# A change to a kernel

A Trainium2 kernel in raw Bass. Each change is traced through the code before it is run; then its result is given, and at the end why.

## The inputs

The reference program's inputs, by name, type and shape:

~~~text
x: float32 [32, 128, 128]
ctx_1024: float32 [32, 128, 128]
mask_BxS2_if1: int32 [32, 128]
L0_attn_W_in: float32 [128, 512]
L0_attn_conv_w: float32 [256, 1, 4]
L0_attn_conv_b: float32 [256]
L0_attn_W_x: float32 [256, 96]
L0_attn_W_dt: float32 [64, 256]
L0_attn_b_dt: float32 [256]
L0_attn_W_out: float32 [256, 128]
L0_attn_A_log: float32 [256, 16]
L0_attn_D: float32 [256]
L0_xattn_Wq: float32 [128, 128]
L0_xattn_Wk: float32 [128, 128]
L0_xattn_Wv: float32 [128, 128]
L0_xattn_Wo: float32 [128, 128]
L0_xattn_bo: float32 [128]
L0_ffn_gate_w: float32 [8, 128]
L0_ffn_w1: float32 [8, 512, 128]
L0_ffn_w2: float32 [8, 128, 512]
L0_ffn_w3: float32 [8, 512, 128]
~~~

## The kernel

This version passes the check below. Parts that the changes do not touch are left out, as marked.

~~~python
import concourse.bass as bass
from concourse import mybir
from contextlib import ExitStack
F32 = mybir.dt.float32
BF16 = mybir.dt.bfloat16
I32 = mybir.dt.int32
U32 = mybir.dt.uint32
ALU = mybir.AluOpType
ACT = mybir.ActivationFunctionType
AX = mybir.AxisListType
P = 128
B, L, D = 32, 128, 128
S = 4
G = B // S
# ... lines 15 to 17 left out
E, F = 8, 512
# ... lines 19 to 26 left out
def build(nc, a, out):
    ctx = ExitStack()
    with ctx:
# ... lines 30 to 110 left out
        rdenT = sb("rdenT", [P, 2, L])
# ... lines 112 to 130 left out
        base = sb("base", [P, E])
# ... lines 132 to 171 left out
        fstats = pT[:, 1, 0, 0:2 * S * 6].rearrange("p (b s k) -> p b s k", b=2, k=6)
        fmv = pT[:, 1, 1, 0:2 * S * 2].rearrange("p (b s k) -> p b s k", b=2, k=2)
        frstd = pT[:, 1, 2, 0:2 * S].rearrange("p (b s) -> p b s", b=2)
        flnv = pT[:, 1, 3, 0:S]
        fin = (x1, x1b)
        bank = [ctx.enter_context(nc.psum_tensor(f"bank{i}", [P, 512], F32)) for i in (0, 1, 2, 3)]
        y_ps = ctx.enter_context(nc.psum_tensor("y_ps", [P, 2, 512], F32))
        bank = [b[:, :] for b in bank] + [y_ps[:, 0], y_ps[:, 1]]
        bank += [ctx.enter_context(nc.psum_tensor(f"bank{i}", [P, 512], F32))[:, :] for i in (6, 7)]
        xg = nc.dram_tensor("xg", (E * STRIDE + P, ROW), F32, kind="Internal").ap()
        y2 = nc.dram_tensor("y2", (2 * B * L + (NT + 1) * P, D), F32, kind="Internal").ap()
        y2r = y2[0:2 * B * L, :].rearrange("(g s t k) d -> g t s (k d)", s=S, t=L, k=2)
        names = """passed w_load w_later w13_load w2_load pool_const dve_const act_const
        x_load0 x_load1 x_load2 ctx_load mask_load xT_ps xT_sb conv_ps conv_sb res_ps res_sb u_sb sres_sb sres_direct
# ... lines 186 to 192 stand in the diff
        yk_load0 yk_load1 yk_load2 yk_load3 acc_s f_stat f_var f_log f_rstd fin_sb fin_rest fin_store0 fin_store1""".split()
        s = {n: sem(n) for n in names}
        xr = a["x"].rearrange("(g s) t d -> g t s d", s=S)
        cr = a["ctx_1024"].rearrange("(g s) t d -> g t s d", s=S)
        mr = a["mask"].rearrange("(g t) -> g t", t=T)
        outr = out.rearrange("(g s) t d -> g t s d", s=S)
        block = ctx.enter_context(nc.Block())
        W_LOADS, W_LATER = [], []
        def load(dst, src):
            W_LOADS.append((dst, src))
        def load_later(dst, src):
            W_LATER.append((dst, src))
        load(w_in[:, :], a["W_in"])
        load(conv_taps, a["conv_w"].partition_broadcast(P))
# ... lines 207 to 223 left out
        def early(eng, which):
            for n in which.split():
# ... lines 226 to 228 left out
        def at(eng, name, count):
            if count > 0:
                eng.wait_ge(s[name], count)
        def parts(m):
            return (m - 1 if m else None), (m + 1 if m + 1 < G else None), (m + 2 if m + 2 < G else None)
# ... lines 234 to 236 left out
        def _(sp):
# ... lines 238 to 247 left out
            for g in range(G - 1):
                at(sp, "cT_ps", g + 1)
                sp.dma_start(cn[:, :, :], cr[g + 1]).then_inc(s["ctx_load"], 16)
                at(sp, "pad_sb", g + 1)
                sp.dma_start(mask_b[:, :], mr[g + 1].partition_broadcast(P)).then_inc(s["mask_load"], 16)
                if g + 3 < G:
                    at(sp, "o_ps", 2 * g + 2)
                    sp.dma_start(xn[g % 3], xr[g + 3]).then_inc(s[f"x_load{g % 3}"], 16)
            at(sp, "y_sum", 17 * G)
            at(sp, "k_sb", G)
            sp.dma_start(w1[:, :, :], a["w1T"]).then_inc(s["w13_load"], 16)
            at(sp, "q_sb", 2 * G)
            at(sp, "o_ps", 2 * G)
            sp.dma_start(w3[:, :, :], a["w3T"]).then_inc(s["w13_load"], 16)
            at(sp, "pv_ps", S * G)
            at(sp, "pT_ps", 16 * G)
# ... lines 264 to 270 left out
            sp.wait_ge(s["scat"], G * 2 * S * 16)
# ... lines 272 to 301 left out
            with sp.Fori(0, G // 4 - 1) as it:
# ... lines 303 to 305 left out
            for b in range(4):
                store(G - 4 + b, b % 2)
            for b in range(2):
                sp.wait_ge(s[f"fin_store{b}"], 16 + 16 * (G // 2))
        @block.gpsimd
        def _(pool):
# ... lines 312 to 318 left out
            link(g_.affine_select(out=ident[:, :], in_=ident[:, :], compare_op=ALU.not_equal, fill=1.0, base=0,
                                  pattern=[[-1, P]], channel_multiplier=1))
            link(g_.memset(causal[:, :], 0.0))
            link(g_.affine_select(out=causal[:, :], in_=causal[:, :], compare_op=ALU.is_ge, fill=NEG, base=0,
                                  pattern=[[-1, L]], channel_multiplier=1))
            link(g_.memset(ones_b[:, :], 1.0))
            link(g_.affine_select(out=tri[:, :], in_=ones_b[:, :], compare_op=ALU.is_gt, fill=0.0, base=0,
                                  pattern=[[1, P]], channel_multiplier=-1))
            link(g_.memset(zrow[:, :], 0.0))
            link(g_.iota(zrow[:, D:D + 1], pattern=[[1, 1]], base=2 * B * L, channel_multiplier=1, allow_small_or_imprecise_dtypes=True))
# ... lines 329 to 333 left out
            link(g_.iota(iota8[:, :], pattern=[[1, E]], base=0, channel_multiplier=0, allow_small_or_imprecise_dtypes=True))
            link(g_.iota(base[:, :], pattern=[[STRIDE, E]], base=0, channel_multiplier=0, allow_small_or_imprecise_dtypes=True))
            link(g_.iota(erow[:, :], pattern=[[STRIDE, E]], base=0, channel_multiplier=0, allow_small_or_imprecise_dtypes=True))
            link(g_.iota(x2_all[:, :, D], pattern=[[2 * L, B]], base=0, channel_multiplier=2, allow_small_or_imprecise_dtypes=True))
            link(g_.iota(k128[:, :], pattern=[[P, B]], base=0, channel_multiplier=0, allow_small_or_imprecise_dtypes=True))
            link(g_.iota(jrow[:, :], pattern=[[1, NT + 8]], base=0, channel_multiplier=0, allow_small_or_imprecise_dtypes=True))
            link(g_.memset(v_block[:, :, :, :], 0.0))
            def step_size(m):
                at(pool, "softp", m + 1)
                at(pool, "a_ps", 2 * NST * m)
                g_.tensor_tensor(delta[:, :, :], zpos[:, :, :], zabs[:, :, :], ALU.add).then_inc(s["delta_sb"], 1)
                at(pool, "delta_sb", m + 1)
                g_.tensor_tensor(du[:, :, :], delta[:, :, :], u[:, m % 2], ALU.mult).then_inc(s["du_sb"], 1)
                at(pool, "du_sb", m + 1)
                for h in range(2):
                    last = g_.memset(delta[:, h, :].rearrange("p (s t) -> p s t", s=S)[:, :, 0:1], RESET)
                last.then_inc(s["delta_set"], 1)
            def times_b(m, n):
                at(pool, "du_sb", m + 1)
                at(pool, "b_sb", NST * m + n + 1)
                if n < 3:
                    at(pool, "s_ps", 16 * m)
                    at(pool, "h_sb", 2 * NST * m)
                else:
                    at(pool, "h_sb", 2 * (NST * m + n - 3) + 2)
                g_.tensor_tensor(bu[:, n % 3], du[:, :, :], b_row[:, n % 3, :].unsqueeze(1).broadcast_to((P, 2, T)), ALU.mult).then_inc(s["bu_sb"], 1)
# ... lines 360 to 366 stand in the diff
                at(pool, "mask_load", 16 * g + 16)
                g_.tensor_scalar(pad[:, :], mask_b[:, :], 0.0, NEG, ALU.is_equal, ALU.mult).then_inc(s["pad_sb"], 1)
                at(pool, "pad_sb", g + 1)
                at(pool, "s_ps", 16 * g)
                g_.tensor_tensor(mbias[:, :, :], pad[:, :].rearrange("p (s t) -> p s t", s=S),
                                 causal[:, :].unsqueeze(1).broadcast_to((P, S, L)), ALU.add).then_inc(s["mask_sb"], 1)
            def add_k(g):
                at(pool, "rotk_sb", 2 * g + 2)
                at(pool, "k_heads_sb", 4 * g)
                g_.tensor_tensor(qk[:, 1, :], rotk[:, 0, :], rotk[:, 1, :], ALU.add).then_inc(s["k_sb"], 1)
            def add_bo(g):
                at(pool, "x1_sb", S * g + S)
                at(pool, "wo_ps", 2 * g)
                g_.tensor_tensor(x1b[:, :, :], x1[:, :, :], bo_b[:, :].unsqueeze(1).broadcast_to((P, S, D)), ALU.add).then_inc(s["x1b_sb"], 1)
            def scatter(w):
                at(pool, "pos_sb", w + 1)
                at(pool, "row_sb", w + 1)
                for t in range(S):
                    for k in range(2):
                        pool.indirect_dma_start(xg[:, :], bass.IndirectOffsetOnAxis(ap=pos[:, t, k:k + 1], axis=0),
                                                x2_all[:, w * S + t, :], None).then_inc(s["scat"], 16)
            b_low(0, 0)
            for n in range(3):
                times_b(0, n)
            for m in range(G):
                w, e, c = parts(m)
                for n in range(NST):
                    if n + 3 < NST:
                        times_b(m, n + 3)
                    if n == 6 and e is not None:
                        b_low(e, 10)
                if m == 0:
# ... lines 399 to 406 stand in the diff
                    step_size(e)
# ... lines 408 to 413 stand in the diff
                    pool.wait_ge(s["y_sb"], 1 + it * 8 + b + 1)
                    plain(pool)
                    pool.indirect_dma_start(y2[:, :], bass.IndirectOffsetOnAxis(ap=dest[:, b:b + 1], axis=0),
                                            ys[:, b % 4, :], None).then_inc(s[f"y_out{b % 4}"], 16)
            with pool.Fori(0, G // 2) as it:
                for b in range(2):
                    pool.wait_ge(s["f_rstd"], 2 * it + b + 1)
                    plain(pool)
                    pool.wait_ge(s[f"fin_store{b}"], 16 + it * 16)
                    plain(pool)
                    for t in range(S // 2, S):
                        g_.tensor_scalar(fin[b][:, t, :], acc[b][:, t, :], fmv[:, b, t, 0:1], frstd[:, b, t:t + 1],
                                         ALU.subtract, ALU.mult).then_inc(s["fin_rest"], 1)
        @block.scalar
        def _(act):
# ... lines 429 to 483 left out
            def decay(m, n, h):
                if n == 0:
                    at(act, "delta_set", m + 1)
                    at(act, "p_sb", 16 * m)
                elif n == 1:
                    at(act, ("pT_sb", "pTd_sb")[h], 8 * m)
# ... lines 490 to 514 left out
            def exps(g, t, k):
                if t >= 2:
                    at(act, "pT_ps", 16 * g + 4 * (t - 2) + 2 * k + 2)
                    at(act, "rden_sb", S * g + t - 1)
                for h in range(8 * k, 8 * k + 8):
                    c, j = divmod(h, 4)
                    if j == 0:
                        at(act, "s_neg", 16 * g + 4 * t + c + 1)
                    last = A(prob[:, t % 2, c, j, :], bank[2 + c][:, j * L:(j + 1) * L], ACT.Exp, bias=nmax[:, t % 2, h:h + 1],
                             accum_out=den[:, t % 2, h:h + 1])
                    if j == 3:
                        last.then_inc(s["p_sb"], 1)
            def pT_out(g, t, c):
                at(act, "pT_ps", 16 * g + 4 * t + c + 1)
                at(act, "pv_ps", S * g + t)
                A(pT_half[c // 2][:, 0], bank[6].rearrange("p (j q) -> p j q", j=4), ACT.Copy).then_inc(s["pT_sb"], 1)
            def widen(g, t):
                at(act, "rden_sb", S * g + t + 1)
                A(rden_wide[:, t % 2, :].rearrange("p (h d) -> p h d", h=H), rden[:, t % 2, :].unsqueeze(2).broadcast_to((P, H, HD)),
                  ACT.Copy).then_inc(s["rden_wide_sb"], 1)
            def rdenT_out(g, t):
                at(act, "rdenT_ps", S * g + t + 1)
                A(rdenT[:, t % 2], bank[(t + 1) % 2][:, 2 * P:3 * P], ACT.Copy).then_inc(s["rdenT_sb"], 1)
# ... lines 538 to 540 left out
            def logits_out(w):
                at(act, "lg_ps", w + 1)
                A(lg_all[:, S * w:S * w + S, :], bank[1][:, 0:S * E].rearrange("p (s e) -> p s e", s=S), ACT.Copy).then_inc(s["lg_sb"], 1)
# ... lines 544 to 573 left out
            for m in range(G):
                w, e, c = parts(m)
                for n in range(NST):
                    if 1 <= n and n + 1 < NST:
                        decay(m, n + 1, 0)
                    if w is not None:
# ... lines 580 to 583 left out
                    if e is not None:
# ... lines 585 to 590 left out
                    if c is not None:
# ... lines 592 to 603 left out
                    if w is not None and n == 1:
                        ln_scale2(w)
                    if e is not None:
# ... lines 607 to 617 left out
                if c is not None:
                    silus(c)
                own_k(g, 2)
                ln_scale1(g, 0)
                own_k(g, 3)
                ln_scale1(g, 1)
                own_k(g, 0)
                x1_in(g, 0)
                own_k(g, 1)
                v_out(g)
                x1_in(g, 1)
                if e is not None:
                    b_out(e, 0)
                    b_out(e, 1)
# ... lines 632 to 639 stand in the diff
                            decay(e, 0, 0)
                        widen(g, t)
                        if e is not None:
                            decay(e, 0, 1)
                    if t + 1 < S:
                        exps(g, t + 1, 0)
                    pT_out(g, t, 2)
                    if t + 1 < S:
                        exps(g, t + 1, 1)
                if e is not None:
                    decay(e, 1, 0)
                rdenT_out(g, S - 1)
                if e is not None:
                    decay(e, 1, 1)
# ... lines 654 to 680 left out
            with act.Fori(0, G // 2) as it:
# ... lines 682 to 689 left out
        def _(dve):
            v_ = nc.vector
            TT = v_.tensor_tensor
# ... lines 693 to 695 left out
            v_.tensor_reduce(out=hot[:, :], in_=ident[:, :].rearrange("p (h d) -> p h d", h=H), axis=AX.X, op=ALU.add).then_inc(s["dve_const"], 1)
            v_.tensor_reduce(out=sel32[:, :], in_=ident[0:96, 0:96].rearrange("p (r j) -> p j r", r=3), axis=AX.X, op=ALU.add).then_inc(s["dve_const"], 1)
            dve.wait_ge(s["dve_const"], 3)
            v_.tensor_reduce(out=own[:, :], in_=hot[:, :].rearrange("p (c j) -> p j c", c=4), axis=AX.X, op=ALU.add).then_inc(s["dve_const"], 1)
            dve.wait_ge(s["w_load"], 16 * NW)
            TT(w_conv[:, :, :], conv_taps, w_in[:, 0:DIN].unsqueeze(1).broadcast_to((P, KCONV, DIN)), ALU.mult).then_inc(s["dve_const"], 1)
# ... lines 702 to 708 left out
            def first_step_size():
                at(dve, "softp", 1)
                TT(delta[:, :, :], zpos[:, :, :], zabs[:, :, :], ALU.add).then_inc(s["delta_sb"], 1)
                at(dve, "delta_sb", 1)
                TT(du[:, :, :], delta[:, :, :], u[:, 0], ALU.mult).then_inc(s["du_sb"], 1)
# ... lines 714 to 717 left out
            def bc_residue(m, b):
                at(dve, "bc_hi", m + 1)
                TT(bc_rest, bank[b][0:96, :], bc3[:, m % 2, :], ALU.subtract).then_inc(s["bc_res1"], 1)
            def states(m, n, h):
                at(dve, "a_ps", 2 * (NST * m + n) + h + 1)
                at(dve, "bu_sb", NST * m + n + 1)
                if n == 2:
                    at(dve, "pv_ps", S * m)
                v_.tensor_tensor_scan(hst[:, n % 3, h, :], bank[(6 if n else 4) + h], bu[:, n % 3, h, :], 0.0, ALU.mult, ALU.add).then_inc(s["h_sb"], 1)
            def times_c(m, n):
# ... lines 728 to 730 left out
                TT(hc[:, n % 3], hst[:, n % 3], bank[2].unsqueeze(1).broadcast_to((P, 2, T)), ALU.mult).then_inc(s["hc_sb"], 1)
            def times_last_c(m, h):
# ... lines 733 to 735 left out
                TT(hc[:, (NST - 1) % 3, h], hst[:, (NST - 1) % 3, h], bank[2], ALU.mult).then_inc(s["hc_sb"], 1)
# ... lines 737 to 744 left out
            def rope_k(g, i, b):
                at(dve, "k_ps", 2 * g + i + 1)
                at(dve, "k_sb", g)
                TT(rotk[:, i, :].rearrange("p (s t) -> p s t", s=S), bank[b].rearrange("p (s t) -> p s t", s=S),
                   rope[:, 2 + i, :].unsqueeze(1).broadcast_to((P, S, L)), ALU.mult).then_inc(s["rotk_sb"], 1)
            def gated(g, h):
                at(dve, "y_sum", 17 * g + 15 + h + 1)
                TT(sres[:, g % 3, h], y_ps[:, h], sres[:, g % 3, h], ALU.mult).then_inc(s["yg_sb"], 1)
# ... lines 753 to 770 left out
            def rope_q(g, r):
                for i in range(2):
                    at(dve, "q_ps", 4 * g + 2 * r + i + 1)
                    TT(rotq[:, i, toks[r]].rearrange("p (s t) -> p s t", s=2), bank[4 + 2 * r + i][:, 0:2 * L].rearrange("p (s t) -> p s t", s=2),
                       rope[:, i, :].unsqueeze(1).broadcast_to((P, 2, L)), ALU.mult).then_inc(s["rotq_sb"], 1)
            def add_q(g, r):
                at(dve, "rotq_sb", 4 * g + 2 * r + 2)
                TT(qk[:, 0, toks[r]], rotq[:, 0, toks[r]], rotq[:, 1, toks[r]], ALU.add).then_inc(s["q_sb"], 1)
            def maxima(g, t, k):
                for c in (2 * k, 2 * k + 1):
                    at(dve, "s_ps", 16 * g + 4 * t + c + 1)
                    v_.tensor_reduce(out=nmax[:, t % 2, 4 * c:4 * c + 4], in_=bank[2 + c].rearrange("p (j m) -> p j m", j=4), axis=AX.X,
                                     op=ALU.max, negate=True).then_inc(s["s_neg"], 1)
            def inverses(g, t):
                at(dve, "p_sb", 16 * g + 4 * t + 4)
                v_.reciprocal(rden[:, t % 2, :], den[:, t % 2, :]).then_inc(s["rden_sb"], 1)
            def widen(g, t):
                at(dve, "rden_sb", S * g + t + 1)
                TT(rden_wide[:, t % 2, :].rearrange("p (h d) -> p h d", h=H), rden[:, t % 2, :].unsqueeze(2).broadcast_to((P, H, HD)),
                   one_col[:, :].unsqueeze(2).broadcast_to((P, H, HD)), ALU.mult).then_inc(s["rden_wide_sb"], 1)
            def pT_out(g, t, c):
                at(dve, "pT_ps", 16 * g + 4 * t + c + 1)
# ... lines 793 to 800 stand in the diff
                for t in ts:
                    end = v_.bn_stats(stats2[:, t, :], bank[1 if t == S - 1 else 3][:, t * D:(t + 1) * D])
                end.then_inc(s["ln2_stat"], 1)
            def second_spread(w):
                at(dve, "ln2_stat", 2 * w + 2)
                for t in range(S):
                    end = v_.bn_aggr(mv2[:, t, :], stats2[:, t, :])
                end.then_inc(s["ln2_var"], 1)
            def second_norm(w):
                at(dve, "ln2_rstd", w + 1)
                for t in range(S):
                    v_.tensor_scalar(x2_all[:, w * S + t, 0:D], bank[1 if t == S - 1 else 3][:, t * D:(t + 1) * D], mv2[:, t, 0:1],
                                     rstd2[:, t:t + 1], ALU.subtract, ALU.mult).then_inc(s["x2_sb"], 1)
            LINKS = 8
            def step(w, c, ins):
                ins.then_inc(s["route"], 1)
            def best(w):
                at(dve, "lg_sb", w + 1)
                for t in range(S):
                    end = v_.max(m8_all[:, w * S + t, :], lg_all[:, w * S + t, :])
                step(w, 1, end)
            def which(w):
                at(dve, "route", LINKS * w + 1)
                for t in range(S):
                    end = v_.max_index(i8[:, t, :], m8_all[:, w * S + t, :], lg_all[:, w * S + t, :])
                step(w, 2, end)
            def cast(w):
                at(dve, "route", LINKS * w + 2)
                step(w, 3, v_.tensor_copy(idxf[:, :, :], i8[:, :, 0:2]))
            def mark(w):
                b = slice(w * S, w * S + S)
                at(dve, "route", LINKS * w + 3)
                step(w, 4, TT(oh_all[:, b, :, :], iota8[:, :].unsqueeze(1).unsqueeze(1).broadcast_to((P, S, 2, E)),
# ... lines 834 to 846 stand in the diff
                step(w, 8, v_.tensor_reduce(out=posf[:, :, :], in_=prk[:, :, :, :], axis=AX.X, op=ALU.add))
            def spots_out(w):
                at(dve, "route", LINKS * w + 8)
                at(dve, "scat", w * 2 * S * 16)
                v_.tensor_copy(pos[:, :, :], posf[:, :, :]).then_inc(s["pos_sb"], 1)
            bc_residue(0, 0)
            first_step_size()
            states(0, 0, 0)
            states(0, 0, 1)
            at(dve, "w_later", 16 * NL)
            for m in range(G):
                w, e, c = parts(m)
# ... lines 859 to 877 stand in the diff
                            second_stats(w, range(S - 1, S))
# ... lines 879 to 892 stand in the diff
                        c_in(0, 1)
                    if m == 0 and n in (5, 7):
                        rope_k(0, (n - 5) // 2, 1)
                times_last_c(g, 0)
                times_last_c(g, 1)
                gated(g, 0)
                gated(g, 1)
                for r in range(2):
                    first_stats(g, r)
# ... lines 902 to 909 stand in the diff
                add_q(g, 1)
                if e is not None:
# ... lines 912 to 917 stand in the diff
                        rope_k(e, 0, 0)
# ... lines 919 to 927 stand in the diff
                        maxima(g, t + 1, 1)
                    elif e is not None:
                        states(e, 0, 0)
                    pT_out(g, t, 3)
                if e is not None:
                    states(e, 0, 1)
# ... lines 934 to 939 stand in the diff
            second_norm(w)
            best(w)
            which(w)
            cast(w)
            mark(w)
            ranked(w)
            spots(w)
            spot_sum(w)
            spots_out(w)
            v_.tensor_copy(tail_i[:, :], base[:, :]).then_inc(s["tail"], 1)
            k = [0]
            def tlink(ins):
                k[0] += 1
# ... lines 953 to 955 left out
            tlink(TT(cnt[:, :], base[:, :], erow[:, :], ALU.subtract))
            tlink(TT(full[:, :, :], cnt[:, :].unsqueeze(2).broadcast_to((P, E, B)), k128[:, :].unsqueeze(1).broadcast_to((P, E, B)), ALU.is_gt))
            tlink(v_.tensor_reduce(out=ntile[:, :], in_=full[:, :, :], axis=AX.X, op=ALU.add))
            tlink(v_.tensor_tensor_scan(cum[:, :], ones8[:, :], ntile[:, :], 0.0, ALU.mult, ALU.add))
            tlink(TT(ind[:, :, :], jrow[:, :].unsqueeze(2).broadcast_to((P, N2, E)), cum[:, :].unsqueeze(1).broadcast_to((P, N2, E)), ALU.is_ge))
            tlink(v_.tensor_reduce(out=t_e[:, :], in_=ind[:, :, :], axis=AX.X, op=ALU.add))
            tlink(v_.tensor_scalar(jump[:, :], ntile[:, :], float(-P), float(STRIDE), ALU.mult, ALU.add))
            tlink(TT(wsum[:, :, :], ind[:, :, :], jump[:, :].unsqueeze(1).broadcast_to((P, N2, E)), ALU.mult))
            tlink(v_.tensor_reduce(out=t_row[:, :], in_=wsum[:, :, :], axis=AX.X, op=ALU.add))
            tlink(v_.tensor_scalar(j128[:, :], jrow[:, :], float(P), None, ALU.mult))
            tlink(TT(t_row[:, :], t_row[:, :], j128[:, :], ALU.add))
# ... lines 967 to 970 left out
            def gate(j, b):
                dve.wait_ge(s["up_ps"], 1 + 2 * j + 2)
                dve.wait_ge(s["silu_sb"], j + 1)
                TT(gg[:, b, :], sl[:, b, :], bank[2 + b], ALU.mult).then_inc(s["gate_sb"], 1)
            def destinations(j, load, turn, slot):
# ... lines 976 to 978 left out
                v_.scalar_tensor_tensor(place[:, slot:slot + 1], second, t_e[:, bass.ds(j, 1)], xs[:, load, D:D + 1],
                                        ALU.is_equal, ALU.add).then_inc(s["place_sb"], 1)
                dve.wait_ge(s["place_sb"], j + 1)
                TT(dest[:, slot:slot + 1], spare[:, slot:slot + 1], place[:, slot:slot + 1], ALU.add).then_inc(s["dest_sb"], 1)
            mm = m8_all[:, :, 0:2].unsqueeze(3).broadcast_to((P, B, 2, E))
            lg2 = lg_all[:, :, :].unsqueeze(2).broadcast_to((P, B, 2, E))
            def gate_gaps(b):
                if b == 1:
                    at(dve, "lg_sb", G)
                    TT(gap, mm, lg2, ALU.subtract).then_inc(s["gap_sb"], 1)
                if b == 2:
                    v_.scalar_tensor_tensor(lab, lg_all[:, :, :], -1.0, lg_all[:, :, :], ALU.mult, ALU.max).then_inc(s["gate_link"], 1)
                if b == 3:
                    dve.wait_ge(s["gate_link"], 1)
                    TT(fac, lab.unsqueeze(2).broadcast_to((P, B, 2, E)), mm, ALU.max).then_inc(s["gate_link"], 1)
# ... lines 994 to 996 left out
                if b == 5:
                    dve.wait_ge(s["gate_link"], 3)
                    dve.wait_ge(s["gap_sb"], 1)
                    TT(keep, fac, gap, ALU.is_ge).then_inc(s["gate_link"], 1)
                if b == 6:
                    dve.wait_ge(s["gate_link"], 4)
                    TT(keep[:, :, 1, :], keep[:, :, 1, :], oh_all[:, :, 0, :], ALU.is_gt).then_inc(s["gate_link"], 1)
# ... lines 1004 to 1025 left out
            TT(gexp, gexp, keep, ALU.mult).then_inc(s["gate_link"], 1)
            dve.wait_ge(s["gate_link"], 7)
            v_.tensor_reduce(out=gsum[:, :, :], in_=gexp, axis=AX.X, op=ALU.add).then_inc(s["gate_link"], 1)
# ... lines 1029 to 1031 left out
            def combine(g, load, turn):
# ... lines 1033 to 1037 left out
                for k in range(2):
                    for t in range(S):
                        src = x2_all[:, bass.ds(g * S + t, 1), 0:D].rearrange("p a d -> p (a d)") if k == 0 else acc[b][:, t, :]
                        v_.scalar_tensor_tensor(acc[b][:, t, :], yk[load][:, 2 * t + k, :],
                                                gates_all[:, bass.ds(g * S + t, 1), k], src, ALU.mult, ALU.add).then_inc(s["acc_s"], 1)
# ... lines 1043 to 1063 left out
            with dve.Fori(1, G // 4) as it:
                four_groups(it)
            last_norm(G - 1, 1, G // 2 - 1)
        @block.tensor
        def _(pe):
# ... lines 1069 to 1092 left out
                    at(pe, "res_sb", 2 * (c - 2) + h)
                MM(bank[b].rearrange("p (s t) -> p s t", s=S), w_in[:, DIN + h * P:DIN + (h + 1) * P], xT[:, :, KCONV - 1:],
                   start=True, stop=True).then_inc(s["res_ps"], 1)
            def bc(m, b):
                at(pe, "u_sb", 2 * m + 2)
                if m:
                    at(pe, "x2_sb", S * (m - 1))
                if m == 1:
                    at(pe, "sres_direct", 4)
                for h in range(2):
                    last = MM(bank[b][0:96, :], w_bc[:, h].rearrange("p r n -> p (r n)"), u[:, m % 2, h, :], start=(h == 0), stop=(h == 1))
                last.then_inc(s["bc_ps"], 1)
            def low_steps(m):
                at(pe, "u_sb", 2 * m + 2)
# ... lines 1107 to 1113 stand in the diff
            def steps(m, bs):
                at(pe, "dtl_sb", m + 1)
                if m:
                    if m + 1 < G:
                        at(pe, "conv_sb", 2 * (m - 1) + 2)
                    else:
                        at(pe, "bc_res1", m + 1)
                for h in range(2):
                    r = slice(DTR * h, DTR * h + DTR)
                    MM(bank[bs[h]], w_dt[r, :], dtl[r, :], start=True, stop=True).then_inc(s["z_ps"], 1)
            def row_b(m, n):
                at(pe, "b_sb", NST * m + n)
                if n == 0:
                    at(pe, "bc3_mid", m + 1)
                    at(pe, "bc3_low", m + 1)
                    at(pe, "v_sb", m)
                    if not m:
# ... lines 1131 to 1137 stand in the diff
                    at(pe, "hc_sb", 17 * m + n)
                else:
                    at(pe, "p_sb", 16 * m)
                    if not m:
                        at(pe, "sres_direct", 4)
                MM(bank[2], sel[:, NST + n, :], bc3[:, m % 2, :], start=True, stop=True).then_inc(s["c_ps"], 1)
            def y_begin(m):
                at(pe, "h_sb", 2 * NST * m + 2)
                for h in range(2):
                    MM(y_ps[:, h], d_diag[:, h, :], u[:, m % 2, h, :], start=True, stop=False, skip_group_check=True)
            def y_add(m, n):
                at(pe, "hc_sb", 17 * m + n + 1)
                for h in range(2):
                    last = MM(y_ps[:, h], ident[:, :], hc[:, n % 3, h, :], start=False, stop=False, skip_group_check=True)
# ... lines 1152 to 1156 left out
                at(pe, "ctx_load", 16 * g + 16)
                if g:
                    at(pe, "x1T_sb", 2 * g)
                for t in range(S):
                    last = TR(bank[b][:, t * L:(t + 1) * L], cn[:, t, :], ident[:, :])
                last.then_inc(s["cT_ps"], 1)
            def keys(g, i, b):
                at(pe, "cT_sb", g + 1)
                if g and i:
                    at(pe, "b_sb", NST * g + 3)
                if i and not g:
                    at(pe, "rotk_sb", 1)
                MM(bank[b], (wkT, wkrT)[i][:, :], cT[:, :], start=True, stop=True).then_inc(s["k_ps"], 1)
            def values(g):
# ... lines 1171 to 1177 stand in the diff
            def residual(g, r):
                at(pe, "h_sb", 2 * (NST * g + NST - 1) + r + 1)
                MM(bank[6 + r][:, 0:2 * D], ident[:, :], xn[g % 3][:, seqs[r], :], start=True, stop=False, skip_group_check=True)
            def first_out(g, h):
                at(pe, "yg_sb", 2 * g + h + 1)
                for r in range(2):
                    for i in range(2):
                        last = MM(bank[6 + r][:, i * D:(i + 1) * D], sres[:, g % 3, h, (2 * r + i) * L:(2 * r + i + 1) * L], w_out[:, h, :],
                                  start=False, stop=(h == 1), skip_group_check=True)
                    if h:
                        last.then_inc(s["o_ps"], 1)
            def keep_warm(n):
                for i in range(n):
                    MM(bank[2][:, 0:P], ident[:, :], ident[:, :], start=True, stop=True)
# ... lines 1192 to 1204 left out
            def scores(g, t, k):
                if t == 0:
                    at(pe, "mask_sb", g + 1)
                    if k:
                        at(pe, "rotq_sb", 4 * g + 2)
                    elif g + 2 < G:
                        at(pe, "res_sb", 2 * g + 2)
                    elif g + 1 < G:
                        at(pe, "z_sb", 2 * (g + 1) + 2)
                for c in (2 * k, 2 * k + 1):
                    if t:
                        at(pe, "p_sb", 16 * g + 4 * (t - 1) + c + 1)
# ... lines 1217 to 1221 left out
                for c in (2 * k, 2 * k + 1):
                    o = bank[2 + c].rearrange("p (j m) -> p j m", j=4)
                    r = slice(32 * c, 32 * c + 32)
                    MM(o, qk[r, 0, t * L:(t + 1) * L], k_heads[r, :, t * L:(t + 1) * L], start=False, stop=True).then_inc(s["s_ps"], 1)
            def head_t(g, t, c):
                at(pe, "p_sb", 16 * g + 4 * t + c + 1)
                if c < 2 and not t:
                    at(pe, "rotq_sb", 4 * g + 4)
                else:
                    at(pe, ("pT_sb", "pTd_sb")[c % 2], 8 * g + 2 * t + c // 2)
                for j in range(4):
                    last = TR(bank[6 + c % 2][:, j * L:(j + 1) * L], prob[:, t % 2, c, j, :], ident[:, :])
                last.then_inc(s["pT_ps"], 1)
            def inverses_t(g, t):
                at(pe, "rden_wide_sb", S * g + t + 1)
                if t:
                    at(pe, "aoT_sb", S * g + t)
                elif g + 1 < G:
                    at(pe, "rotk_sb", 2 * (g + 1) + 2)
                else:
                    at(pe, "v_sb", g + 1)
                TR(bank[(t + 1) % 2][:, 2 * P:3 * P], rden_wide[:, t % 2, :], ident[:, :]).then_inc(s["rdenT_ps"], 1)
            def heads_v(g, t):
                at(pe, "pT_sb", 8 * g + 2 * t + 2)
                at(pe, "pTd_sb", 8 * g + 2 * t + 2)
# ... lines 1247 to 1255 stand in the diff
                                  start=(j == 0), stop=(j == 3), skip_group_check=True)
                last.then_inc(s["pv_ps"], 1)
            def second_out(g, ts):
                b = bank[1 if S - 1 in ts else 3]
                cols = slice(ts[0] * D, (ts[-1] + 1) * D)
                at(pe, "x1b_sb", g + 1)
                at(pe, "aoT_sb", S * g + ts[-1] + 1)
                MM(b[:, cols], ident[:, :], x1b[:, ts[0]:ts[-1] + 1, :], start=True, stop=False, skip_group_check=True)
                for t in ts:
                    last = MM(b[:, t * D:(t + 1) * D], aoT[:, t * L:(t + 1) * L], woT[:, :], start=False, stop=True, skip_group_check=True)
                last.then_inc(s["wo_ps"], 1)
            def x2_t(w):
                at(pe, "x2_sb", S * w + S)
                for t in range(S):
                    last = TR(bank[1][:, t * L:(t + 1) * L], x2_all[:, w * S + t, 0:D], ident[:, :])
                last.then_inc(s["x2T_ps"], 1)
            def logits(w):
                at(pe, "x2T_sb", w + 1)
                for t in range(S):
                    last = MM(bank[1][:, t * E:(t + 1) * E], x2T[:, t * L:(t + 1) * L], gate_wT[:, :], start=True, stop=True)
                last.then_inc(s["lg_ps"], 1)
            def ranks(w):
# ... lines 1278 to 1284 stand in the diff
                    if t < S:
                        for k in range(2):
                            last = MM(o, tri[:, :], oh_all[:, w * S + t, k, :], start=(t == 0 and k == 0), stop=(k == 1))
                last.then_inc(s["rank_ps"], 1)
            x_t(0, 3)
            pe.wait_ge(s["w_load"], 16 * NW)
            pe.wait_ge(s["dve_const"], 5)
            conv(0, 0, (0, 1, 2, 3), 0)
            conv(0, 1, (0, 1, 2, 3), 1)
            res(0, 0, 2)
            bc(0, 0)
            at(pe, "u_sb", 2)
            low_steps(0)
# ... lines 1298 to 1309 left out
            for m in range(G):
                w, e, c = parts(m)
                g = m
                for n in range(NST):
                    if n == 3 and w is not None:
                        x2_t(w)
                    if n == NST - 1:
                        residual(g, 0)
                    row_c(m, n)
                    if n + 3 < NST:
                        row_b(m, n + 3)
                    if n:
                        y_add(m, n - 1)
                    else:
                        y_begin(m)
                    if m == 0:
                        if n == 2:
                            c_t(0, 1)
                        if n in (4, 6):
                            keys(0, (n - 4) // 2, 1)
# ... lines 1330 to 1337 stand in the diff
                        if n == 10:
                            low_steps(e)
                        if n == 11:
                            steps(e, (3, 1))
                    if c is not None:
                        if n == 4:
                            x_t(c, 3)
                        if n in (5, 6):
                            conv(c, 0, ((0, 1), (2, 3))[n - 5], 3)
                        if n in (7, 8, 9):
                            conv(c, 1, {7: (0,), 8: (1,), 9: (2, 3)}[n], 3)
                        if n in (12, 13):
                            res(c, n - 12, 3)
# ... lines 1351 to 1354 left out
                first_out(g, 1)
                values(g)
                keep_warm(6)
                x1_t(g, 0)
                queries(g, 0)
                x1_t(g, 1)
                if e is not None:
                    row_b(e, 0)
                scores(g, 0, 0)
                if e is not None:
                    row_b(e, 1)
                scores(g, 0, 1)
                queries(g, 1)
# ... lines 1368 to 1380 stand in the diff
                        keys(e, 1, 1)
                    if t + 1 < S:
                        scores(g, t + 1, 1)
                    head_t(g, t, 2)
                    head_t(g, t, 3)
                inverses_t(g, S - 1)
                heads_v(g, S - 1)
                second_out(g, range(S - 1))
                second_out(g, (S - 1,))
            w = G - 1
            x2_t(w)
            logits(w)
            ranks(w)
# ... lines 1394 to 1465 left out
~~~

## The check

Each version is built for the chip and then run in the instruction-level simulator with its race detector on. The run must end, and the outputs must be finite and agree with the reference within bounds. A version can fail by a data race, a semaphore race, a deadlock, NaN or inf, wrong values, a read of memory that it has not written, or a refusal by the build. The simulator fills memory that was never written with NaN and refuses most reads of bytes that still belong to an earlier tile.

## Change 1, to the kernel above

~~~diff
--- before.py
+++ after.py
@@ -186,7 +186,7 @@
         bc_ps dtl_ps bc_hi bc_res1 bc_mid_s bc3_mid bc3_low dtl_sb z_ps z_sb zexp_sb softp delta_sb du_sb delta_set
         b_ps b_sb bu_sb a_ps h_sb c_ps hc_sb y_sum yg_sb o_ps
         ln1_stat ln1_var ln1_log ln1_rstd x1_sb x1b_sb x1T_ps x1T_sb cT_ps cT_sb k_ps rotk_sb k_sb k_heads_sb v_ps v_sb q_ps rotq_sb q_sb
-        pad_sb mask_sb s_ps s_neg p_sb rden_sb rden_wide_sb pT_ps pT_sb pTd_sb pv_ps rdenT_ps rdenT_sb aoT_sb wo_ps
+        pad_sb mask_sb s_ps s_neg p_sb rden_sb rden_wide_sb pT_ps pT_sb pTd_sb pv_ps rdenT_ps rdenT_sb rdenTd_sb aoT_sb wo_ps
         ln2_stat ln2_var ln2_log ln2_rstd x2_sb x2T_ps x2T_sb lg_ps lg_sb route rank_ps pos_sb row_sb scat
         tail tail_store table_sb table_link gap_sb gexp_sb gate_link
         xs_load0 xs_load1 xs_load2 xs_load3 xsT_ps xsT_sb up_ps silu_sb gate_sb gT_ps gT_sb y_ps_s y_sb place_sb dest_sb y_out0 y_out1 y_out2 y_out3
@@ -360,7 +360,7 @@
             def b_low(m, n):
                 at(pool, "bc_mid_s", m + 1)
                 at(pool, "bu_sb", NST * (m - 1) + n)
-                at(pool, "scat", (m - 2) * 2 * S * 16)
+                at(pool, "scat", (m - 3) * 2 * S * 16)
                 g_.tensor_tensor(bc3[64:96, m % 2, :], bc_rest[64:96, :], bc_mid[64:96, :], ALU.subtract).then_inc(s["bc3_low"], 1)
                 at(pool, "bc3_low", m + 1)
             def masks(g):
@@ -399,8 +399,8 @@
                     at(pool, "w_later", 16 * NL)
                     add_k(0)
                 masks(m)
-                if w is not None:
-                    scatter(w)
+                if m >= 2:
+                    scatter(m - 2)
                 add_bo(m)
                 if e is not None:
                     at(pool, "q_sb", 2 * m + 1)
@@ -408,6 +408,7 @@
                     add_k(e)
                     for n in range(3):
                         times_b(e, n)
+            scatter(G - 2)
             scatter(G - 1)
             with pool.Fori(0, NT // 8) as it:
                 for b in range(8):
@@ -632,8 +633,6 @@
                 exps(g, 0, 0)
                 exps(g, 0, 1)
                 for t in range(S):
-                    if t:
-                        rdenT_out(g, t - 1)
                     pT_out(g, t, 0)
                     if t == S - 1:
                         if e is not None:
@@ -793,8 +792,13 @@
                 at(dve, "pv_ps", S * g + t)
                 v_.tensor_copy(pT_half[c // 2][:, 1], bank[7].rearrange("p (j q) -> p j q", j=4)).then_inc(s["pTd_sb"], 1)
             def normed(g, t):
+                if t < S - 1:
+                    at(dve, "rdenT_ps", S * g + t + 1)
+                    v_.tensor_copy(rdenT[:, t % 2], bank[(t + 1) % 2][:, 2 * P:3 * P]).then_inc(s["rdenTd_sb"], 1)
+                    at(dve, "rdenTd_sb", (S - 1) * g + t + 1)
+                else:
+                    at(dve, "rdenT_sb", g + 1)
                 at(dve, "pv_ps", S * g + t + 1)
-                at(dve, "rdenT_sb", S * g + t + 1)
                 TT(aoT[:, t * L:(t + 1) * L], bank[t % 2][:, 0:L], rdenT[:, t % 2], ALU.mult).then_inc(s["aoT_sb"], 1)
             def second_stats(w, ts):
                 at(dve, "wo_ps", 2 * w + (2 if S - 1 in ts else 1))
@@ -834,13 +838,14 @@
                               idxf[:, :, :].unsqueeze(3).broadcast_to((P, S, 2, E)), ALU.is_equal))
                 v_.tensor_copy(x2_all[:, b, D + 1], idxf[:, :, 1]).then_inc(s["row_sb"], 1)
             def ranked(w):
-                rk = bank[1][:, 2 * S * E:(3 * S + 1) * E].rearrange("p (s e) -> p s e", e=E)
+                rk = bank[1][:, 3 * P:3 * P + (S + 1) * E].rearrange("p (s e) -> p s e", e=E)
                 at(dve, "rank_ps", w + 1)
                 step(w, 5, TT(rank[:, :, :], rk[:, 0:S, :], base[:, :].unsqueeze(1).broadcast_to((P, S, E)), ALU.add))
+                at(dve, "route", LINKS * w + 5)
+                step(w, 6, TT(base[:, :], base[:, :], rk[:, S, :], ALU.add))
             def spots(w):
                 b = slice(w * S, w * S + S)
-                at(dve, "route", LINKS * w + 5)
-                step(w, 6, TT(base[:, :], base[:, :], bank[1][:, (3 * S) * E:(3 * S + 1) * E], ALU.add))
+                at(dve, "route", LINKS * w + 6)
                 step(w, 7, TT(prk[:, :, :, :], rank[:, :, :].unsqueeze(2).broadcast_to((P, S, 2, E)), oh_all[:, b, :, :], ALU.mult))
             def spot_sum(w):
                 at(dve, "route", LINKS * w + 7)
@@ -859,19 +864,14 @@
                 g = m
                 for n in range(1, NST):
                     states(m, n, 0)
+                    if n == 1 and m >= 2:
+                        spots(m - 2)
+                        spot_sum(m - 2)
+                        spots_out(m - 2)
                     if n == 1 and w is not None:
                         normed(w, S - 1)
                         second_stats(w, range(S - 1))
                     times_c(m, n - 1)
-                    if w is not None:
-                        if n == 6:
-                            which(w)
-                        if n == 7:
-                            mark(w)
-                        if n == 9:
-                            ranked(w)
-                        if n == 10:
-                            spot_sum(w)
                     states(m, n, 1)
                     if w is not None:
                         if n == 1:
@@ -879,14 +879,6 @@
                             second_spread(w)
                         if n == 2:
                             second_norm(w)
-                        if n == 5:
-                            best(w)
-                        if n == 6:
-                            cast(w)
-                        if n == 9:
-                            spots(w)
-                        if n == 10:
-                            spots_out(w)
                     if n == 4 and e is not None:
                         bc_residue(e, 3)
                     if n == 3 and m == 0:
@@ -902,8 +894,12 @@
                     first_spread(g, r)
                 for r in range(2):
                     first_norm(g, r)
+                if w is not None:
+                    best(w)
                 rope_q(g, 0)
                 add_q(g, 0)
+                if w is not None:
+                    which(w)
                 for k in range(2):
                     maxima(g, 0, k)
                 rope_q(g, 1)
@@ -912,6 +908,9 @@
                     c_in(e, 0)
                     b_out(e, 2)
                 for t in range(S):
+                    if t == S - 1 and w is not None:
+                        ranked(w)
+                        normed(g, t - 1)
                     if t + 1 < S:
                         maxima(g, t + 1, 0)
                     if t == 0 and e is not None:
@@ -919,9 +918,12 @@
                     inverses(g, t)
                     if t + 1 < S:
                         widen(g, t)
-                    if t:
+                    if t and not (t == S - 1 and w is not None):
                         normed(g, t - 1)
                     pT_out(g, t, 1)
+                    if t == 1 and w is not None:
+                        cast(w)
+                        mark(w)
                     if t == 0 and e is not None:
                         rope_k(e, 1, 1)
                     if t + 1 < S:
@@ -934,6 +936,9 @@
                 else:
                     normed(g, S - 1)
             w = G - 1
+            spots(w - 1)
+            spot_sum(w - 1)
+            spots_out(w - 1)
             second_stats(w, range(S - 1))
             second_stats(w, range(S - 1, S))
             second_spread(w)
@@ -1107,7 +1112,7 @@
                 if m == 1:
                     at(pe, "rotk_sb", 2)
                 else:
-                    at(pe, "route", 8 * (m - 2) + 6)
+                    at(pe, "lg_sb", m - 1)
                 for h in range(2):
                     last = MM(bank[1], w_dtl[:, h].rearrange("p r n -> p (r n)"), u[:, m % 2, h, :], start=(h == 0), stop=(h == 1))
                 last.then_inc(s["dtl_ps"], 1)
@@ -1131,7 +1136,7 @@
                         at(pe, "dtl_sb", 1)
                         at(pe, "dve_const", 8)
                 if n == 3:
-                    at(pe, "rdenT_sb", S * m)
+                    at(pe, "rdenT_sb", m)
                 MM(bank[1 if n < 3 else 0], sel[:, n, :], bc3[:, m % 2, :], start=True, stop=True).then_inc(s["b_ps"], 1)
             def row_c(m, n):
                 if n:
@@ -1171,7 +1176,7 @@
                 if g + 1 < G:
                     at(pe, "z_sb", 2 * (g + 1) + 2)
                 else:
-                    at(pe, "route", 8 * (g - 1) + 6)
+                    at(pe, "lg_sb", g)
                 for t in range(S):
                     last = MM(bank[1][:, t * D:(t + 1) * D], cT[:, t * L:(t + 1) * L], wvT[:, :], start=True, stop=True)
                 last.then_inc(s["v_ps"], 1)
@@ -1247,9 +1252,9 @@
                 at(pe, "v_sb", g + 1)
                 at(pe, "x1T_sb", 2 * g + 2)
                 if t:
-                    at(pe, "rdenT_sb", S * g + t)
-                if t >= 2:
-                    at(pe, "aoT_sb", S * g + t - 1)
+                    at(pe, "aoT_sb", S * g + t)
+                if t == S - 1 and g:
+                    at(pe, "route", 8 * (g - 1) + 6)
                 for j in range(4):
                     for c in range(4):
                         last = MM(bank[t % 2][32 * c:32 * c + 32, 0:L], v_block[:, t, 4 * c + j, :], pT_half[c // 2][:, c % 2, j, :],
@@ -1278,7 +1283,7 @@
                 at(pe, "route", 8 * w + 4)
                 at(pe, "lg_sb", w + 1)
                 for t in range(S + 1):
-                    o = bank[1][:, (2 * S + t) * E:(2 * S + t + 1) * E]
+                    o = bank[1][:, 3 * P + t * E:3 * P + (t + 1) * E]
                     for r in range(t):
                         for k in range(2):
                             last = MM(o, ones_b[:, :], oh_all[:, w * S + r, k, :], start=(r == 0 and k == 0), stop=(t == S and r == S - 1 and k == 1))
@@ -1330,8 +1335,6 @@
                     if w is not None:
                         if n == 4:
                             logits(w)
-                        if n == 8:
-                            ranks(w)
                     if e is not None:
                         if n == 3:
                             bc(e, 3)
@@ -1368,13 +1371,16 @@
                 if e is not None:
                     c_t(e, 0)
                     row_b(e, 2)
-                    keys(e, 0, 0)
                 for t in range(S):
                     if t + 1 < S:
                         scores(g, t + 1, 0)
+                    if t == 0 and e is not None:
+                        keys(e, 0, 0)
                     if t:
                         inverses_t(g, t - 1)
                         heads_v(g, t - 1)
+                    if t == S - 1 and w is not None:
+                        ranks(w)
                     head_t(g, t, 0)
                     head_t(g, t, 1)
                     if t == 0 and e is not None:
~~~

### Trace

**Step 1. The hunks in order.**
- Names: adds semaphore `rdenTd_sb`.
- `b_low`: the `scat` wait drops from `(m - 2)` to `(m - 3)` groups.
- Pool loop: `scatter(w)` becomes `scatter(m - 2)`, with `scatter(G - 2)` after the loop.
- ACT: `rdenT_out(g, t - 1)` is removed for t = 1..3; only t = S-1 stays.
- `normed`: DVE copies `rdenT` itself for t < 3 and counts `rdenTd_sb`; t = 3 waits `rdenT_sb` g+1.
- `ranked`/`spots`: rank columns move to bank 1, 384 to 423; the `base` update (step 6) moves into `ranked`.
- DVE loop: `spots`, `spot_sum`, `spots_out` for m-2 at n = 1; `best`, `which`, `cast`, `mark`, `ranked` go into the attention half.
- DVE tail: spots of G-2 are added.
- PE: `low_steps` and `values` wait on `lg_sb`; `row_b` waits `rdenT_sb` m; `heads_v` waits `aoT_sb` and `route`; `ranks` gets new columns and a new place; `keys(e, 0, 0)` moves behind `scores(g, 1, 0)`.

**Step 2. Counts of `rdenT_sb` and `rdenTd_sb`.** ACT now increments `rdenT_sb` once per group, so after group g it is g+1. `normed(g, 3)` waits g+1 and `row_b(m, 3)` waits m; both agree. `rdenTd_sb` rises three times per group: g=0 gives 1, 2, 3; g=5, t=1 expects 3·5+2 = 17, and 15 earlier copies plus two make 17. The RAW from copy to multiply on one engine needs a semaphore, and `at(dve, "rdenTd_sb", (S - 1) * g + t + 1)` supplies it. The copy reads fp32 PSUM into SBUF and the multiply has one PSUM input, both legal on VectorE.

**Step 3. Does the ACT removal drop an ordering?** ACT `widen(g, 3)` overwrites `rden_wide[:, 1]`, which PE reads in `inverses_t(g, 1)`. The removed `rdenT_out(g, 1)` used to wait for that read. ACT at t = 3 first runs `pT_out(g, 3, 0)`, which waits `pv_ps` S·g+3, raised by `heads_v(g, 2)`. PE issues that after `inverses_t(g, 1)`, and the Trainium skill (TensorE: Matmul & The Clock Gate) says matmuls start and complete in program order. The overwrite stays ordered. For `rdenT[:, 1]`, ACT's write at t = 3 follows `rdenT_ps` 4g+4; that transpose waited `aoT_sb` 4g+3, after `normed(g, 1)` had read it. DVE's write at (g+1, 1) waits `rdenT_ps` 4(g+1)+2; that transpose waited `aoT_sb` 4(g+1)+1, after `normed(g, 3)` had read it. DVE `widen(g, 2)` follows `normed(g, 0)`, which waited `rdenT_ps` 4g+1.

**Step 4. `heads_v` banks.** At t = 1 it writes bank 1, where `normed(g, 0)` copied columns 256 to 383; the wait `aoT_sb` 4g+1 comes after that copy. At t = 2 it writes bank 0: `aoT_sb` 4g+2 covers the copy of t = 1 from bank 0 and the multiply of t = 0. At t = 3 it writes bank 1: `aoT_sb` 4g+3 covers the copy of t = 2, and `route` 8(g-1)+6 covers both rank reads. At t = 0, `inverses_t(g, 0)` just before it waits `rotk_sb` 2(g+1)+2, so both rope reads are over.

**Step 5. Can `ranks(w)` collide with a DVE read of bank 1?** PE at t = 3 runs `inverses_t(g, 2)` (bank 1, 256 to 383), `heads_v(g, 2)` (bank 0), then `ranks` (bank 1, 384 to 423). DVE must copy columns 256 to 383 for `normed(g, 2)`, which could start during `ranks`. The program places `ranked(w)` before `normed(g, t - 1)` at t = 3, and `ranked` waits `rank_ps` w+1, so the copy follows `ranks`. The earlier bank-1 multiply of `normed(g, 1)` is covered by `aoT_sb` 4g+2 in `inverses_t(g, 2)`. The transposed data survives the `start` flags, which clear bits and not data (PSUM page of the Trainium skill). Later, `second_out(g, (S - 1,))` overwrites 384 to 511 only after `heads_v(g, 3)`, which waited `route` +6.

For the last group, outside the loop, `x2_t` waits the `second_norm` reads, `logits` waits `x2T_sb`, and `ranks` waits `lg_sb`. Columns end at 424, inside 512.

**Step 6. Bank 1 earlier in the iteration.** `low_steps(e)` at n = 10 of iteration m waits `lg_sb` e-1 = m, which is `logits_out(m - 1)`. No rank data is in the bank then: ranks of m-1 come later in iteration m, and those of m-2 were read in iteration m-1. `values(G - 1)` waits `lg_sb` G-1, again group G-2. Both hold.

**Step 7. Route numbering.** In iteration g, DVE issues steps 7 and 8 of g-2 at n = 1, then 1 to 6 of g-1. The first trip is g = 1: `best(0)` gives 1, `ranked(0)` gives 5 and 6. At g = 2, `spots(0)` waits 6, then gives 7 and 8; `best(1)` gives 9, and `which(1)` waits 9. At g = 7, spots 5 then routing 6; after the loop spots 6, then all of 7. The order is monotone. `rank` is overwritten by `ranked(g - 1)` after `spots(g - 2)`. Step 6 waits step 5 before it changes `base`, and the next `ranked` follows waits on higher route values.

**Step 8. Deadlock at t = 3?** `ranked` blocks DVE until PE passes `heads_v(g, 2)`. That needs `pT_sb` 8g+6 (ACT's `pT_out(g, 2, 2)` at t = 2), `pTd_sb` 8g+6 (DVE's `pT_out(g, 2, 3)` at t = 2), `rden_wide_sb` 4g+3 (`widen` at t = 2) and `aoT_sb` 4g+2 (`normed(g, 1)` at t = 2). Those that DVE raises all stand before `ranked` in DVE order, and ACT's `pT_out(g, 2, 2)` needs only DVE work before `ranked`. `ranks` needs `route` 8w+4 from `mark` at t = 1, also earlier. `best` needs `logits_out`; `logits` is issued by PE at n = 4. No cycle appears.

**Step 9. `keys(e, 0, 0)` moved.** DVE at t = 0 does `maxima(g, 1, 0)` before `rope_k(e, 0, 0)`, matching PE's new order of `scores(g, 1, 0)` then keys. `scores(g, 1, 0)` waits `p_sb` of t = 0, which ACT produces before its t loop. Bank 0 holds the context transpose until `cT_sb` g+1, which keys waits for.

**Step 10. Scatter.** `spots_out(m - 2)` waits `scat` (m-2)·64; `scatter(m - 3)` was issued at the end of pool iteration m-1, ahead of the `times_b(m, ·)` that DVE already needs. At m = 7, `b_low(7)` runs in iteration 6 and waits 4·64; scatters 0 to 3 are issued by iteration 5. With the old constant it would wait for `scatter(4)`, which stands later on the same queue, so the relaxed number is needed. What bytes that wait was meant to guard does not appear: `b_low` touches `bc3`, `bc_rest` and `bc_mid`, while the scatter reads `pos` and `x2_all`. After the loop `spots_out(7)` waits 7·64, met by `scatter(6)`. `pos` is guarded by full totals, and SP's total G·64 is unchanged.

**Step 11. What stays unseen.** Hidden lines might wait on `rdenT_sb` with the old count, or alias a buffer; no printed line shows either.

**Step 12. Weighing.** No fault was found. The riskiest new access is the copy of bank 1 columns 256 to 383 beside `ranks` in the same bank; the line that closes it is `at(dve, "rank_ps", w + 1)` in `ranked`, placed ahead of `normed(g, t - 1)`. The forecast is that the version passes.

Verdict before the run: it passes the check (chance of passing: 86 in 100).

### Result

The version passed the check. It also gave the right result on a Trainium2 chip.

## Why change 1 passed

A near version deadlocked:

~~~text
DeadlockException: Deadlock detected!
simulate(): machine quiescent with 22 timeline(s) still parked — deadlock:
  Core 0: PL waits for an instruction of its own.
  The program has branches, so an instruction said to be still to come may never run.
  Core 0: PL is stuck at I-776 (TensorTensor, kernel.py:364): scat (Sem195) is 0 and must be >= 128. PL I-811 (DMACopy, kernel.py:386) would add 16, but comes 19 instructions af
~~~

From that version to this one:

~~~diff
--- before.py
+++ after.py
@@ -361,5 +361,5 @@
                 at(pool, "bc_mid_s", m + 1)
                 at(pool, "bu_sb", NST * (m - 1) + n)
-                at(pool, "scat", (m - 2) * 2 * S * 16)
+                at(pool, "scat", (m - 3) * 2 * S * 16)
                 g_.tensor_tensor(bc3[64:96, m % 2, :], bc_rest[64:96, :], bc_mid[64:96, :], ALU.subtract).then_inc(s["bc3_low"], 1)
                 at(pool, "bc3_low", m + 1)
~~~

The change moves each scatter of the Pool loop one iteration later (the last of them, `scatter(G - 2)`, to just after the loop): `scatter(w)` with w = m-1 becomes `scatter(m - 2)`. `b_low(e, 10)` runs at n == 6, before that call, on the same Pool instruction stream. One group counts 2·S·16 = 128 on `scat`.

In the near version the wait was still `(m - 2) * 2 * S * 16`. At m = 2, `b_low(3, 10)` needs 128, that is all of `scatter(0)`. But `scatter(0)` now stands at the end of that same iteration. The message shows this: PL stuck on the TensorTensor with `scat` at 0, needing 128, while the DMACopy that would add 16 comes later on PL itself.

With `(m - 3)`, `b_low(3, 10)` needs 0, and `b_low(e, 10)` needs groups 0 to e-4, all issued by iteration e-2. At e = 7 that is 4·128 = 512, from scatters 0 to 3. In the kernel before the change the old constant was met, because iteration 1 already issued `scatter(0)`.

The rule comes from the code and the message: a wait cannot be met by an increment issued later on the same queue. `pos` stays guarded by `spots_out`, which waits `w * 2 * S * 16`.

The trace in hindsight. The forecast was right. Step 10 decided it: it found that the old constant would wait for a scatter "which stands later on the same queue". Its example, `b_low(7)`, is sound, but the first block is at `b_low(3, 10)`.

Step 10 is false in its counts: "(m-2)·64", "4·64", "7·64" and "G·64" should use 128, since 2·4·16 = 128. Step 9 is false in "until `cT_sb` g+1": `keys(e, 0, 0)` with e = g+1 waits g+2.

Step 11's doubt about left-out lines is settled for the simulator and for the one reported chip result. Step 10's question of what bytes the `b_low` wait guards remains open.

To carry over. When an issue of DMAs is moved a loop iteration later on a queue, recount every wait on their semaphore that stands earlier on that same queue, starting at the first trip with a positive count.
